# A change to a kernel

A Trainium2 kernel in Tile for eight cores. Each change is traced through the code before it is run; then its result is given, and at the end why.

## The inputs

From the reference program:

~~~python
kernel_name = 'mk_adj_preln_d4_adj_256_7b1ac9'
~~~

The reference program's inputs, by name, type and shape, before any split over the cores:

~~~text
x: bfloat16 [128, 128, 256]
adj: bfloat16 [128, 128]
L0_gnn_edge_bias: bfloat16 [128, 256]
L0_gnn_gate_weight: bfloat16 [256, 1]
L0_gnn_bias_gate: bfloat16 [128, 1]
L0_gnn_out_edge_bias: bfloat16 [128, 256]
L0_gnn_out_gate_weight: bfloat16 [256, 1]
L0_gnn_out_bias_gate: bfloat16 [128, 1]
L0_gnn_loop_gate: bfloat16 [256, 1]
L1_gnn_Wqkv: bfloat16 [256, 768]
L1_gnn_Wo: bfloat16 [256, 256]
L2_gnn_W1: bfloat16 [256, 512]
L2_gnn_W2: bfloat16 [512, 1024]
L2_gnn_W3: bfloat16 [1024, 256]
L3_gnn_W1: bfloat16 [512, 256]
L3_gnn_b1: bfloat16 [512]
L3_gnn_g1: bfloat16 [512]
L3_gnn_be1: bfloat16 [512]
L3_gnn_W2: bfloat16 [256, 512]
L3_gnn_b2: bfloat16 [256]
L3_gnn_g2: bfloat16 [256]
L3_gnn_be2: bfloat16 [256]
~~~

## The kernel

This version passes the check below.

~~~python
import concourse.bass as bass
import concourse.tile as tile
from concourse import mybir
from concourse.libnrt import PhysicalAddress, logical_to_physical_core_id
from concourse.replica_groups import get_dma_mask_from_physical
BF = mybir.dt.bfloat16
F32 = mybir.dt.float32
ALU = mybir.AluOpType
ACTF = mybir.ActivationFunctionType
AX = mybir.AxisListType
RG = [list(range(8))]
GB = 2
NG = 16 // GB
LA = 2
W = GB * 128
CPB = 512 // W
EPS = 1e-5
def input_shard_spec():
    return {"x": (("core_a", "core_b", "hbm"), None, None)}
def kernel(tc, ins, outs):
    nc = tc.nc
    x_in = ins["x"]
    out = outs[0]
    load = {"act": 0.0, "dve": 22000.0}
    def evict(dst, src, n, relu=False, eng=None, bf_src=False):
        ca = n / 1.2 + 51
        cd = n / 0.96 / (2 if bf_src else 1) + 65
        if eng is None:
            eng = "act" if load["act"] + ca <= load["dve"] + cd else "dve"
        if eng == "act":
            load["act"] += ca
            nc.scalar.activation(dst, src, ACTF.Relu if relu else ACTF.Copy)
        else:
            load["dve"] += cd
            if relu:
                nc.vector.tensor_scalar_max(dst, src, 0.0)
            else:
                nc.vector.tensor_copy(dst, src)
    cst = tc.alloc_tile_pool(name="cst", bufs=1)
    wp = tc.alloc_tile_pool(name="wp", bufs=1)
    xp = tc.alloc_tile_pool(name="xp", bufs=1)
    sm = tc.alloc_tile_pool(name="sm", bufs=4)
    wk = tc.alloc_tile_pool(name="wk", bufs=4)
    ps = tc.alloc_tile_pool(name="ps", bufs=1, space=bass.MemoryType.PSUM)
    banks = {"A": 3, "B": 2, "D": 2, "C": 1}
    def psf(name, tag="B"):
        return ps.tile([128, 512], F32, name=name, tag="ps" + tag, bufs=banks[tag])
    def psb(name, tag="B"):
        return ps.tile([128, 1024], BF, name=name, tag="ps" + tag, bufs=banks[tag])
    adj = cst.tile([128, 128], BF, name="adj")
    nc.sync.dma_start(out=adj[:], in_=ins["adj"][:, :])
    xg = []
    for g in range(NG):
        t = xp.tile([128, GB, 256], BF, name=f"x0_{g}")
        xg.append(t)
        src = x_in[g * GB:(g + 1) * GB, :, :].rearrange("b n d -> n b d")
        nc.sync.dma_start(out=t[:], in_=src)
        if g == 0:
            gw = cst.tile([128, 2, 3], BF, name="gw")
            for i, k in enumerate(["L0_gnn_gate_weight", "L0_gnn_out_gate_weight", "L0_gnn_loop_gate"]):
                nc.scalar.dma_start(out=gw[:, :, i:i + 1], in_=ins[k][:, :].rearrange("(k p) o -> p k o", p=128))
            gb = cst.tile([128, 3], BF, name="gb")
            nc.vector.memset(gb[:, 2:3], 0.0)
            nc.scalar.dma_start(out=gb[:, 0:1], in_=ins["L0_gnn_bias_gate"][:, :])
            nc.scalar.dma_start(out=gb[:, 1:2], in_=ins["L0_gnn_out_bias_gate"][:, :])
            eb = cst.tile([128, 2, 256], BF, name="eb")
            oeb = cst.tile([128, 2, 256], BF, name="oeb")
            for j in range(2):
                nc.scalar.dma_start(out=eb[:, j, :], in_=ins["L0_gnn_edge_bias"][:, :])
                nc.scalar.dma_start(out=oeb[:, j, :], in_=ins["L0_gnn_out_edge_bias"][:, :])
            wqkv = wp.tile([128, 2, 768], BF, name="wqkv")
            nc.sync.dma_start(out=wqkv[:], in_=ins["L1_gnn_Wqkv"][:, :].rearrange("(k p) n -> p k n", p=128))
            wo = wp.tile([128, 2, 256], BF, name="wo")
            nc.sync.dma_start(out=wo[:], in_=ins["L1_gnn_Wo"][:, :].rearrange("(k p) n -> p k n", p=128))
    w1 = wp.tile([128, 2, 512], BF, name="w1")
    nc.sync.dma_start(out=w1[:], in_=ins["L2_gnn_W1"][:, :].rearrange("(k p) n -> p k n", p=128))
    w2 = wp.tile([128, 4, 1024], BF, name="w2")
    nc.sync.dma_start(out=w2[:], in_=ins["L2_gnn_W2"][:, :].rearrange("(k p) n -> p k n", p=128))
    w3 = wp.tile([128, 8, 256], BF, name="w3")
    nc.sync.dma_start(out=w3[:], in_=ins["L2_gnn_W3"][:, :].rearrange("(k p) n -> p k n", p=128))
    f1 = wp.tile([128, 4, 256], BF, name="f1")
    nc.sync.dma_start(out=f1[:], in_=ins["L3_gnn_W1"][:, :].rearrange("(k p) n -> p k n", p=128))
    f2 = wp.tile([128, 2, 512], BF, name="f2")
    nc.sync.dma_start(out=f2[:], in_=ins["L3_gnn_W2"][:, :].rearrange("(k p) n -> p k n", p=128))
    gbe = cst.tile([128, 12], BF, name="gbe")
    for nm, o, w in (("L3_gnn_g1", 0, 4), ("L3_gnn_be1", 4, 4), ("L3_gnn_g2", 8, 2), ("L3_gnn_be2", 10, 2)):
        nc.scalar.dma_start(out=gbe[:, o:o + w], in_=ins[nm].rearrange("(c p) -> p c", p=128))
    identf = cst.tile([128, 128], F32, name="identf")
    nc.gpsimd.memset(identf[:], 0.0)
    nc.gpsimd.affine_select(out=identf[:], in_=identf[:], compare_op=ALU.not_equal, fill=1.0,
                            base=0, pattern=[[-1, 128]], channel_multiplier=1)
    ident = cst.tile([128, 128], BF, name="ident")
    nc.vector.tensor_copy(ident[:], identf[:])
    ones = cst.tile([128, 128], BF, name="ones")
    nc.vector.memset(ones[:], 1.0)
    mhalf = cst.tile([128, 8], F32, name="mhalf")
    nc.gpsimd.memset(mhalf[:], -0.5)
    gbef = cst.tile([128, 12], F32, name="gbef")
    nc.vector.tensor_copy(gbef[:], gbe[:])
    sel = {}
    for nj, w in ((8, 1.0 / 8.0), (4, 1.0 / (8 * 2048.0))):
        s = cst.tile([8 * nj, nj], F32, name=f"sel{nj}")
        nc.vector.tensor_reduce(
            out=s[:], in_=identf[:8 * nj, :8 * nj].rearrange("p (r j) -> p j r", j=nj), axis=AX.X, op=ALU.add)
        nc.vector.tensor_scalar_mul(s[:], s[:], w)
        sel[nj] = s
    def origin_times(a, b, name):
        m = cst.tile([128, 128], BF, name=name + "m")
        nc.vector.tensor_scalar(m[:], a, 0.0, None, op0=ALU.is_le)
        u = cst.tile([128, 128], BF, name=name + "u")
        nc.vector.scalar_tensor_tensor(out=u[:], in0=a, scalar=-1.0, in1=m[:], op0=ALU.add, op1=ALU.mult)
        r = cst.tile([128, 128], BF, name=name)
        nc.vector.scalar_tensor_tensor(out=r[:], in0=u[:], scalar=1.0, in1=b, op0=ALU.add, op1=ALU.mult)
        return r
    pt = psb("adjTp")
    nc.tensor.transpose(pt[:, 0:128], adj[:], ident[:])
    adjT = cst.tile([128, 128], BF, name="adjT")
    nc.vector.tensor_copy(adjT[:], pt[:, 0:128])
    ainT = origin_times(adjT[:], adjT[:], "ainT")
    aoutT = origin_times(adj[:], adjT[:], "aoutT")
    wT = cst.tile([128, 128], BF, name="wT")
    nc.vector.tensor_mul(wT[:], adjT[:], adjT[:])
    mask4 = cst.tile([128, 4, 128], BF, name="mask4")
    adj16 = cst.tile([128, 128], BF, name="adj16")
    nc.vector.tensor_scalar_mul(adj16[:], adj[:], 16.0)
    for j in range(4):
        nc.gpsimd.affine_select(out=mask4[:, j, :], in_=adj16[:], compare_op=ALU.is_ge, fill=-1e30,
                                base=0, pattern=[[-1, 128]], channel_multiplier=1)
    an = cst.tile([128, 128], F32, name="an")
    nc.vector.tensor_add(an[:], adj[:], identf[:])
    anT = cst.tile([128, 128], F32, name="anT")
    nc.vector.tensor_add(anT[:], adjT[:], identf[:])
    dg = cst.tile([128, 4], F32, name="dg")
    nc.vector.reduce_sum(out=dg[:, 0:1], in_=an[:], axis=AX.X)
    nc.vector.reduce_sum(out=dg[:, 1:2], in_=anT[:], axis=AX.X)
    dgs = cst.tile([128, 128], F32, name="dgs")
    nc.vector.tensor_mul(dgs[:], an[:], identf[:])
    nc.vector.reduce_sum(out=dg[:, 2:3], in_=dgs[:], axis=AX.X)
    nc.vector.tensor_add(dg[:, 0:1], dg[:, 0:1], dg[:, 1:2])
    nc.vector.tensor_sub(dg[:, 0:1], dg[:, 0:1], dg[:, 2:3])
    dinv = cst.tile([128, 1], F32, name="dinv")
    nc.gpsimd.tensor_tensor(dinv[:], dg[:, 0:1], mhalf[:, 0:1], ALU.pow)
    anb = cst.tile([128, 128], F32, name="anb")
    nc.vector.tensor_scalar_mul(anb[:], an[:], dinv[:])
    pt2 = psf("ahTp")
    nc.tensor.transpose(pt2[:, 0:128], anb[:], identf[:])
    ahT = cst.tile([128, 128], BF, name="ahT")
    nc.vector.tensor_scalar_mul(ahT[:], pt2[:, 0:128], dinv[:])
    wq3T = wp.tile([128, 2, 3, 256], BF, name="wq3T")
    for s in range(3):
        p = psb(f"wqT{s}")
        for jc in range(2):
            for kc in range(2):
                nc.tensor.transpose(p[:, jc * 256 + kc * 128: jc * 256 + kc * 128 + 128],
                                    wqkv[:, kc, s * 256 + jc * 128: s * 256 + jc * 128 + 128], ident[:])
        evict(wq3T[:, :, s, :], p[:, 0:512].rearrange("p (j c) -> p j c", j=2), 512, bf_src=True)
    amat = wp.tile([128, 2, 256], BF, name="amat")
    wvo = wp.tile([128, 2, 256], BF, name="wvo")
    pa = psf("pa")
    for cc in range(2):
        for jc in range(2):
            nc.tensor.matmul(pa[:, cc * 256:(cc + 1) * 256], lhsT=wq3T[:, jc, 0, cc * 128:(cc + 1) * 128],
                             rhs=wq3T[:, jc, 1, :], start=(jc == 0), stop=(jc == 1))
    evict(amat[:].rearrange("p a b -> p (a b)"), pa[:], 512)
    pv = psf("pv")
    for cc in range(2):
        for jc in range(2):
            nc.tensor.matmul(pv[:, cc * 256:(cc + 1) * 256], lhsT=wq3T[:, jc, 2, cc * 128:(cc + 1) * 128],
                             rhs=wo[:, jc, :], start=(jc == 0), stop=(jc == 1))
    evict(wvo[:].rearrange("p a b -> p (a b)"), pv[:], 512)
    f1T = wp.tile([128, 2, 512], BF, name="f1T")
    f2T = wp.tile([128, 4, 256], BF, name="f2T")
    def prep_l3():
        p = psb("f1Tp", "C")
        for dc in range(2):
            for hc in range(4):
                nc.tensor.transpose(p[:, dc * 512 + hc * 128: dc * 512 + hc * 128 + 128],
                                    f1[:, hc, dc * 128:(dc + 1) * 128], ident[:])
        evict(f1T[:].rearrange("p a b -> p (a b)"), p[:], 1024, bf_src=True)
        p = psb("f2Tp", "C")
        for hc in range(4):
            for oc in range(2):
                nc.tensor.transpose(p[:, hc * 256 + oc * 128: hc * 256 + oc * 128 + 128],
                                    f2[:, oc, hc * 128:(hc + 1) * 128], ident[:])
        evict(f2T[:].rearrange("p a b -> p (a b)"), p[:], 1024, bf_src=True)
    def layernorm_relu(x, nm):
        st = sm.tile([128, GB // 2, 2, 3], F32, name="st_" + nm, tag="st" + nm[0])
        for pr in range(GB // 2):
            nc.vector.bn_stats(out=st[:, pr, :, :].rearrange("p a b -> p (a b)"),
                               in_=x[:, 2 * pr:2 * pr + 2, :].rearrange("p b d -> p d b"))
            load["dve"] += 600
        ve = sm.tile([128, GB], F32, name="ve_" + nm, tag="ve" + nm[0])
        nc.gpsimd.tensor_scalar(ve[:], st[:].rearrange("p a b c -> p (a b) c")[:, :, 2], 1.0 / 256.0, EPS,
                                op0=ALU.mult, op1=ALU.add)
        rs = sm.tile([128, GB], F32, name="rs_" + nm, tag="rs" + nm[0])
        nc.gpsimd.tensor_tensor(rs[:], ve[:], mhalf[:, 0:GB], ALU.pow)
        h = wk.tile([128, GB, 256], BF, name="h_" + nm, tag="h" + nm[0])
        for b in range(GB):
            nc.vector.tensor_scalar(h[:, b, :], x[:, b, :], st[:, b // 2, b % 2, 1:2], rs[:, b:b + 1],
                                    op0=ALU.subtract, op1=ALU.mult)
        nc.vector.tensor_scalar_max(h[:], h[:], 0.0)
        load["dve"] += GB * 252 + GB * 67 + 65
        return h
    def transpose_h(h, nm, pst="B"):
        p = psb("hTp_" + nm, pst)
        pv_ = p[:, 0:2 * W].rearrange("p (c b n) -> p c b n", c=2, b=GB)
        for b in range(GB):
            for c in range(2):
                nc.tensor.transpose(pv_[:, c, b, :], h[:, b, c * 128:(c + 1) * 128], ident[:])
        hT = wk.tile([128, 2, W], BF, name="hT_" + nm, tag="hT" + nm[0])
        evict(hT[:].rearrange("p c n -> p (c n)"), p[:, 0:2 * W], 2 * W, bf_src=True)
        return hT
    def agg_T(h, mT, nch, nm, tag, pst):
        r = wk.tile([128, nch, W], BF, name="ag_" + nm, tag=tag)
        for c0 in range(0, nch, CPB):
            p = psf("agp_" + nm, pst)
            for c in range(c0, c0 + CPB):
                for b in range(GB):
                    o = (c - c0) * W + b * 128
                    nc.tensor.matmul(p[:, o:o + 128], lhsT=h[:, b, c * 128:(c + 1) * 128], rhs=mT[:],
                                     start=True, stop=True)
            evict(r[:, c0:c0 + CPB, :].rearrange("p c n -> p (c n)"), p[:], 512)
        return r
    def linear_T(dst, wgt, src, nk, nm, pst, relu=False, hook=None):
        nm_ = dst.shape[1]
        for m0 in range(0, nm_, CPB):
            p = psf(nm, pst)
            for m in range(m0, m0 + CPB):
                o = (m - m0) * W
                for k in range(nk):
                    nc.tensor.matmul(p[:, o:o + W], lhsT=wgt[:, k, m * 128:(m + 1) * 128], rhs=src[:, k, :],
                                     start=(k == 0), stop=(k == nk - 1))
            if hook:
                hook(m0, p)
            if CPB == 1:
                evict(dst[:, m0, :], p[:], 512, relu=relu)
            else:
                evict(dst[:, m0:m0 + CPB, :], p[:].rearrange("p (c n) -> p c n", c=CPB), 512, relu=relu)
    h3T = xp.tile([128, 4, NG * W], BF, name="h3T")
    bst = cst.tile([128, 2, NG, 2, 3], F32, name="bst")
    def layer0(g, x):
        h = layernorm_relu(x, f"a{g}")
        hT = transpose_h(h, f"a{g}")
        pg = psf(f"pg{g}")
        for b in range(GB):
            o = pg[:, b * 4:b * 4 + 3]
            for k in range(2):
                nc.tensor.matmul(o, lhsT=hT[:, k, b * 128:(b + 1) * 128], rhs=gw[:, k, :], start=(k == 0), stop=False)
            nc.tensor.matmul(o, lhsT=ident[:], rhs=gb[:], start=False, stop=True)
        gt = sm.tile([128, GB, 3], F32, name=f"gt{g}", tag="gt")
        nc.scalar.activation(gt[:], pg[:, 0:4 * GB].rearrange("p (b f) -> p b f", f=4)[:, :, 0:3], ACTF.Tanh, scale=0.5)
        gs = sm.tile([128, GB, 3], F32, name=f"gs{g}", tag="gs")
        nc.gpsimd.tensor_scalar(gs[:], gt[:], 0.5, 0.5, op0=ALU.mult, op1=ALU.add)
        u = wk.tile([128, GB, 256], BF, name=f"u{g}", tag="u")
        for pr in range(GB // 2):
            pin = psf(f"pin{g}")
            nc.tensor.matmul(pin[:], lhsT=ainT[:], rhs=h[:, 2 * pr:2 * pr + 2, :].rearrange("p b d -> p (b d)"),
                             start=True, stop=False)
            nc.tensor.matmul(pin[:], lhsT=ident[:], rhs=eb[:].rearrange("p b d -> p (b d)"), start=False, stop=True)
            pou = psf(f"pou{g}")
            nc.tensor.matmul(pou[:], lhsT=aoutT[:], rhs=h[:, 2 * pr:2 * pr + 2, :].rearrange("p b d -> p (b d)"),
                             start=True, stop=False)
            nc.tensor.matmul(pou[:], lhsT=ident[:], rhs=oeb[:].rearrange("p b d -> p (b d)"), start=False, stop=True)
            for b in (2 * pr, 2 * pr + 1):
                q = (b % 2) * 256
                nc.vector.tensor_scalar_mul(u[:, b, :], h[:, b, :], gs[:, b, 2:3])
                nc.vector.scalar_tensor_tensor(out=u[:, b, :], in0=pin[:, q:q + 256], scalar=gs[:, b, 0:1],
                                               in1=u[:, b, :], op0=ALU.mult, op1=ALU.add)
                nc.vector.scalar_tensor_tensor(out=u[:, b, :], in0=pou[:, q:q + 256], scalar=gs[:, b, 1:2],
                                               in1=u[:, b, :], op0=ALU.mult, op1=ALU.add)
        nc.vector.scalar_tensor_tensor(out=x[:], in0=u[:], scalar=0.0, in1=x[:], op0=ALU.max, op1=ALU.add)
        load["dve"] += GB * (192 + 392 * 2) + GB * 267 + 65
    def layer1(g, x):
        h = layernorm_relu(x, f"b{g}")
        hT = transpose_h(h, f"b{g}", "D")
        tT = wk.tile([128, 2, W], BF, name=f"tT{g}", tag="tT")
        linear_T(tT, amat, hT, 2, f"tTp{g}", "D")
        sc = psf(f"sc{g}", "D")
        nc.tensor.matmul(sc[:, 0:W], lhsT=ident[:], rhs=mask4[:, 0:GB, :].rearrange("p b s -> p (b s)"),
                         start=True, stop=False)
        for b in range(GB):
            for k in range(2):
                nc.tensor.matmul(sc[:, b * 128:(b + 1) * 128], lhsT=tT[:, k, b * 128:(b + 1) * 128],
                                 rhs=hT[:, k, b * 128:(b + 1) * 128], start=False, stop=(b == GB - 1 and k == 1))
        v = wk.tile([128, GB, 256], BF, name=f"v{g}", tag="v")
        for pr in range(GB // 2):
            p = psf(f"vp{g}", "D")
            for j in range(2):
                b = 2 * pr + j
                for k in range(2):
                    nc.tensor.matmul(p[:, j * 256:(j + 1) * 256], lhsT=hT[:, k, b * 128:(b + 1) * 128],
                                     rhs=wvo[:, k, :], start=(k == 0), stop=(k == 1))
            evict(v[:, 2 * pr:2 * pr + 2, :].rearrange("p b d -> p (b d)"), p[:], 512)
        mx = sm.tile([128, GB], F32, name=f"mx{g}", tag="mx")
        nc.vector.tensor_reduce(out=mx[:], in_=sc[:, 0:W].rearrange("p (b s) -> p b s", b=GB), axis=AX.X, op=ALU.max)
        nb = sm.tile([128, GB], F32, name=f"nb{g}", tag="nb")
        nc.vector.tensor_scalar_mul(nb[:], mx[:], -1.0 / 16.0)
        p_ = wk.tile([128, GB, 128], BF, name=f"p{g}", tag="p")
        rsum = sm.tile([128, GB], F32, name=f"rsum{g}", tag="rsum")
        for b in range(GB):
            nc.scalar.activation(p_[:, b, :], sc[:, b * 128:(b + 1) * 128], ACTF.Exp, bias=nb[:, b:b + 1],
                                 scale=1.0 / 16.0, accum_out=rsum[:, b:b + 1])
        load["act"] += GB * 344
        rinv = sm.tile([128, GB], F32, name=f"rinv{g}", tag="rinv")
        nc.vector.reciprocal(rinv[:], rsum[:])
        pp = psb(f"pTp{g}", "D")
        for b in range(GB):
            nc.tensor.transpose(pp[:, b * 128:(b + 1) * 128], p_[:, b, :], ident[:])
        pT = wk.tile([128, W], BF, name=f"pT{g}", tag="pT")
        evict(pT[:], pp[:, 0:W], W, bf_src=True)
        for pr in range(GB // 2):
            py = psf(f"py{g}", "D")
            for j in range(2):
                b = 2 * pr + j
                nc.tensor.matmul(py[:, j * 256:(j + 1) * 256], lhsT=pT[:, b * 128:(b + 1) * 128], rhs=v[:, b, :],
                                 start=True, stop=True)
            for j in range(2):
                b = 2 * pr + j
                nc.vector.scalar_tensor_tensor(out=x[:, b, :], in0=py[:, j * 256:(j + 1) * 256],
                                               scalar=rinv[:, b:b + 1], in1=x[:, b, :], op0=ALU.mult, op1=ALU.add)
        load["dve"] += GB * 133 + 265 + GB * 392
    def layer2(g, x):
        h = layernorm_relu(x, f"c{g}")
        aT = agg_T(h, wT, 2, f"c{g}", "aTc", "A")
        h1 = wk.tile([128, GB, 512], BF, name=f"h1_{g}", tag="h1")
        for b in range(GB):
            p = psf(f"h1p{g}", "A")
            for k in range(2):
                nc.tensor.matmul(p[:], lhsT=aT[:, k, b * 128:(b + 1) * 128], rhs=w1[:, k, :],
                                 start=(k == 0), stop=(k == 1))
            evict(h1[:, b, :], p[:], 512, relu=True)
        a2 = agg_T(h1, wT, 4, f"d{g}", "a2", "A")
        h2T = wk.tile([128, 8, W], BF, name=f"h2T{g}", tag="h2T")
        linear_T(h2T, w2, a2, 4, f"h2p{g}", "A", relu=True)
        su = wk.tile([128, GB, 256], BF, name=f"su{g}", tag="su")
        for pr in range(GB // 2):
            p = psf(f"sup{g}", "A")
            for j in range(2):
                b = 2 * pr + j
                for k in range(8):
                    nc.tensor.matmul(p[:, j * 256:(j + 1) * 256], lhsT=h2T[:, k, b * 128:(b + 1) * 128],
                                     rhs=w3[:, k, :], start=(k == 0), stop=(k == 7))
            evict(su[:, 2 * pr:2 * pr + 2, :].rearrange("p b d -> p (b d)"), p[:], 512)
        for pr in range(GB // 2):
            p = psf(f"x3p{g}", "A")
            sl = slice(2 * pr, 2 * pr + 2)
            nc.tensor.matmul(p[:], lhsT=wT[:], rhs=su[:, sl, :].rearrange("p b d -> p (b d)"), start=True, stop=True)
            nc.vector.tensor_add(x[:, sl, :].rearrange("p b d -> p (b d)"), p[:],
                                 x[:, sl, :].rearrange("p b d -> p (b d)"))
            load["dve"] += 600
    def layer3a(g, x):
        h = layernorm_relu(x, f"d{g}")
        aT = agg_T(h, ahT, 2, f"e{g}", "aTe", "C")
        def stats(m, p):
            nc.vector.bn_stats(out=bst[:, m // 2, g, :, :].rearrange("p c s -> p (c s)"),
                               in_=p[:].rearrange("p (c n) -> p n c", c=2))
            load["dve"] += 600
        linear_T(h3T[:, :, g * W:(g + 1) * W], f1T, aT, 2, f"h3p{g}", "C", hook=stats)
    for g in range(LA):
        layer0(g, xg[g])
        layer1(g, xg[g])
    for g in range(NG + 1):
        if g == 1:
            prep_l3()
        if g >= 1:
            layer3a(g - 1, xg[g - 1])
        if g + LA < NG:
            layer0(g + LA, xg[g + LA])
            layer1(g + LA, xg[g + LA])
        if g < NG:
            layer2(g, xg[g])
    x3s = xg
    def exchange(st, nj, nm):
        p = psf("xp_" + nm)
        nc.tensor.transpose(p[:nj, 0:128], st, identf[:])
        mine = sm.tile([nj, 128], F32, name="mine_" + nm)
        nc.vector.tensor_copy(mine[:], p[:nj, 0:128])
        recv = sm.tile([8 * nj, 128], F32, name="recv_" + nm)
        with tc.collective(replica_groups=RG, shared_outs=[recv[:]], sems=1) as cc:
            inc = cc.remote_dma_broadcast_einops(recv[:], mine[:], remote_sem=cc.sems[0],
                                                 repeat="R j f -> S (R j) f")
            cc.wait_inc(cc.sems[0], inc, acquire=[recv[:]])
        p2 = psf("xq_" + nm)
        nc.tensor.matmul(p2[:, 0:nj], lhsT=recv[:], rhs=sel[nj][:], start=True, stop=True)
        r = sm.tile([128, nj], F32, name="tot_" + nm)
        nc.vector.tensor_copy(r[:], p2[:, 0:nj])
        return r
    def affine(mean, ex2, gam, bet, w, nm):
        v = sm.tile([128, w], F32, name="v_" + nm)
        nc.vector.tensor_mul(v[:], mean, mean)
        nc.vector.tensor_sub(v[:], ex2, v[:])
        nc.vector.tensor_scalar(v[:], v[:], 0.0, EPS, op0=ALU.max, op1=ALU.add)
        r = sm.tile([128, w], F32, name="r_" + nm)
        nc.gpsimd.tensor_tensor(r[:], v[:], mhalf[:, 0:w], ALU.pow)
        s = sm.tile([128, w], F32, name="s_" + nm)
        nc.vector.tensor_mul(s[:], r[:], gam)
        t = sm.tile([128, w], F32, name="t_" + nm)
        nc.vector.tensor_mul(t[:], mean, s[:])
        nc.vector.tensor_sub(t[:], bet, t[:])
        return s, t
    mv = sm.tile([128, 4, 2], F32, name="mv")
    for m in range(4):
        nc.vector.bn_aggr(out=mv[:, m, :], in_=bst[:, m // 2, :, m % 2, :])
    st1 = sm.tile([128, 2, 4], F32, name="st1")
    nc.vector.tensor_copy(st1[:, 0, :], mv[:, :, 0])
    sq1 = sm.tile([128, 4], F32, name="sq1")
    nc.vector.tensor_mul(sq1[:], mv[:, :, 0], mv[:, :, 0])
    nc.vector.tensor_add(st1[:, 1, :], mv[:, :, 1], sq1[:])
    tot1 = exchange(st1[:].rearrange("p a b -> p (a b)"), 8, "bn1")
    s1, t1 = affine(tot1[:, 0:4], tot1[:, 4:8], gbef[:, 0:4], gbef[:, 4:8], 4, "bn1")
    hb = h3T
    osb = xp.tile([128, 16, 2, 130], BF, name="osb")
    nc.gpsimd.memset(osb[:, :, :, 128:130], 1.0)
    gram = [psf("gram0", "D"), psf("gram1", "D")]
    for q in range(8):
        sl = slice(q * 256, (q + 1) * 256)
        for m in range(4):
            if m % 2 == 0:
                nc.scalar.activation(hb[:, m, sl], h3T[:, m, sl], ACTF.Relu, bias=t1[:, m:m + 1], scale=s1[:, m:m + 1])
            else:
                nc.vector.tensor_scalar(h3T[:, m, sl], h3T[:, m, sl], s1[:, m:m + 1], t1[:, m:m + 1],
                                        op0=ALU.mult, op1=ALU.add)
                nc.vector.tensor_scalar_max(hb[:, m, sl], h3T[:, m, sl], 0.0)
        p = psf(f"op{q}", "AB"[q % 2])
        for j in range(2):
            b = 2 * q + j
            for k in range(4):
                nc.tensor.matmul(p[:, j * 256:(j + 1) * 256], lhsT=hb[:, k, b * 128:(b + 1) * 128],
                                 rhs=f2T[:, k, :], start=(k == 0), stop=(k == 3))
        if q % 2 == 0:
            nc.scalar.copy(osb[:, 2 * q:2 * q + 2, :, 0:128], p[:].rearrange("p (b c f) -> p b c f", b=2, c=2))
        else:
            nc.vector.tensor_copy(osb[:, 2 * q:2 * q + 2, :, 0:128], p[:].rearrange("p (b c f) -> p b c f", b=2, c=2))
        for b in (2 * q, 2 * q + 1):
            for c in range(2):
                nc.tensor.matmul(gram[c][:, 0:129], lhsT=osb[:, b, c, 0:128], rhs=osb[:, b, c, 0:129],
                                 start=(b == 0), stop=(b == 15))
    st2 = sm.tile([128, 4], F32, name="st2")
    for c in range(2):
        nc.vector.tensor_copy(st2[:, c:c + 1], gram[c][:, 128:129])
        dgm = sm.tile([128, 128], F32, name="dgm", tag="dgm")
        nc.vector.scalar_tensor_tensor(out=dgm[:], in0=gram[c][:, 0:128], scalar=1.0, in1=identf[:],
                                       op0=ALU.mult, op1=ALU.mult, accum_out=st2[:, 2 + c:3 + c])
    tot2 = exchange(st2[:], 4, "bn2")
    s2, t2 = affine(tot2[:, 0:2], tot2[:, 2:4], gbef[:, 8:10], gbef[:, 10:12], 2, "bn2")
    pst = psf("pst")
    for i, v in enumerate((s2, t2)):
        for c in range(2):
            d = sm.tile([128, 128], BF, name="dst", tag="dst")
            nc.vector.tensor_scalar_mul(d[:], ident[:], v[:, c:c + 1])
            nc.tensor.matmul(pst[:, i * 256 + c * 128:i * 256 + c * 128 + 128], lhsT=ones[:], rhs=d[:],
                             start=True, stop=True)
    stb = sm.tile([128, 2, 256], BF, name="stb")
    nc.scalar.copy(stb[:].rearrange("p a b -> p (a b)"), pst[:])
    ysb = xp.tile([128, 16, 256], BF, name="ysb")
    sw = stb[:, 0, :].rearrange("p (c f) -> p c f", c=2)
    for b in range(16):
        g, j = divmod(b, GB)
        ob = osb[:, b, :, 0:128]
        nc.vector.tensor_mul(ob, ob, sw)
        xb = x3s[g][:, j, :]
        nc.vector.tensor_add(xb, xb, stb[:, 1, :])
        nc.vector.tensor_add(ysb[:, b, :].rearrange("p (c f) -> p c f", c=2), xb.rearrange("p (c f) -> p c f", c=2), ob)
    wk.release()
    fin = tc.alloc_tile_pool(name="fin", bufs=1)
    NC = 4
    every = fin.tile([128, NC, 7, 1024], BF, name="every")
    with tc.collective(replica_groups=RG, shared_outs=[every[:]], sems=NC) as cc:
        for arm in tc.SwitchCoreId([mybir.EngineType.Pool, mybir.EngineType.SP], n=128):
            rank = arm.logical % 8
            base = arm.logical - rank
            phys = [logical_to_physical_core_id(base + r) for r in range(8)]
            masks = [get_dma_mask_from_physical(phys[r], phys[0]) for r in range(8)]
            if rank != 0:
                pa = PhysicalAddress.from_phys(phys[0])
                for g in range(NC):
                    cc.remote_dma(every[:, g, rank - 1, :], ysb[:, g * 4:g * 4 + 4, :].rearrange("p b d -> p (b d)"),
                                  remote_sem=cc.sems[g], pid=pa.pnc, routing_id=pa.rid, dma_engine_mask=masks[rank])
            else:
                cc.wait_entry_barrier(synchronizes=[])
                inc = sum(m.bit_count() for m in masks[1:])
                for g in range(NC):
                    nc.sync.dma_start(out=out[g * 4:(g + 1) * 4, :, :].rearrange("b n d -> n b d"),
                                      in_=ysb[:, g * 4:(g + 1) * 4, :])
                for g in range(NC):
                    cc.wait_inc(cc.sems[g], inc, acquire=[every[:, g, :, :]])
                    for r in range(1, 8):
                        nc.sync.dma_start(
                            out=out[r * 16 + g * 4:r * 16 + (g + 1) * 4, :, :].rearrange("b n d -> n b d"),
                            in_=every[:, g, r - 1, :].rearrange("p (b d) -> p b d", b=4))
    fin.release()
    ps.release()
    sm.release()
    xp.release()
    wp.release()
    cst.release()
~~~

## The check

Each version is built for the chip and then run in the instruction-level simulator with its race detector on. The run must end, and the outputs must be finite and agree with the reference within bounds. A version can fail by a data race, a semaphore race, a deadlock, NaN or inf, wrong values, a read of memory that it has not written, or a refusal by the build. The simulator fills memory that was never written with NaN and refuses most reads of bytes that still belong to an earlier tile. Tile gives a tile its slot at its first write; tiles of one tag take their slots in the order in which the code first writes them, while other ready work may be reordered; a deadlock over slots is found when the kernel is built. The race detector takes semaphore waits and drains, with what follows from them, as order. Queue order serves between TensorE's matmuls and transposes, except in the row-tile case below; on another engine it does not order a compute instruction's write after an earlier compute instruction's read, whatever the distance. It also counts as data races, when nothing orders them, two engines on one PSUM bank and 32-partition quadrant, reads included; two matmuls from different row tiles of one tiling mode into one bank and quadrant; and two Pool instructions in which different Q7 cores both read or both write the same 16 partitions, the cores being counted from each operand's start partition. A wait on an engine's compute instruction covers its earlier compute instructions. Most reads of SBUF or PSUM bytes last written under another tensor's name are refused, padding included.

## Change 1, to the kernel above

~~~diff
--- before.py
+++ after.py
@@ -42,49 +42,49 @@
     sm = tc.alloc_tile_pool(name="sm", bufs=4)
     wk = tc.alloc_tile_pool(name="wk", bufs=4)
     ps = tc.alloc_tile_pool(name="ps", bufs=1, space=bass.MemoryType.PSUM)
-    banks = {"A": 3, "B": 2, "D": 2, "C": 1}
+    banks = {"A": 3, "B": 3, "C": 2}
     def psf(name, tag="B"):
         return ps.tile([128, 512], F32, name=name, tag="ps" + tag, bufs=banks[tag])
     def psb(name, tag="B"):
         return ps.tile([128, 1024], BF, name=name, tag="ps" + tag, bufs=banks[tag])
-    adj = cst.tile([128, 128], BF, name="adj")
-    nc.sync.dma_start(out=adj[:], in_=ins["adj"][:, :])
     xg = []
-    for g in range(NG):
+    def load_x(g):
         t = xp.tile([128, GB, 256], BF, name=f"x0_{g}")
         xg.append(t)
-        src = x_in[g * GB:(g + 1) * GB, :, :].rearrange("b n d -> n b d")
-        nc.sync.dma_start(out=t[:], in_=src)
-        if g == 0:
-            gw = cst.tile([128, 2, 3], BF, name="gw")
-            for i, k in enumerate(["L0_gnn_gate_weight", "L0_gnn_out_gate_weight", "L0_gnn_loop_gate"]):
-                nc.scalar.dma_start(out=gw[:, :, i:i + 1], in_=ins[k][:, :].rearrange("(k p) o -> p k o", p=128))
-            gb = cst.tile([128, 3], BF, name="gb")
-            nc.vector.memset(gb[:, 2:3], 0.0)
-            nc.scalar.dma_start(out=gb[:, 0:1], in_=ins["L0_gnn_bias_gate"][:, :])
-            nc.scalar.dma_start(out=gb[:, 1:2], in_=ins["L0_gnn_out_bias_gate"][:, :])
-            eb = cst.tile([128, 2, 256], BF, name="eb")
-            oeb = cst.tile([128, 2, 256], BF, name="oeb")
-            for j in range(2):
-                nc.scalar.dma_start(out=eb[:, j, :], in_=ins["L0_gnn_edge_bias"][:, :])
-                nc.scalar.dma_start(out=oeb[:, j, :], in_=ins["L0_gnn_out_edge_bias"][:, :])
-            wqkv = wp.tile([128, 2, 768], BF, name="wqkv")
-            nc.sync.dma_start(out=wqkv[:], in_=ins["L1_gnn_Wqkv"][:, :].rearrange("(k p) n -> p k n", p=128))
-            wo = wp.tile([128, 2, 256], BF, name="wo")
-            nc.sync.dma_start(out=wo[:], in_=ins["L1_gnn_Wo"][:, :].rearrange("(k p) n -> p k n", p=128))
-    w1 = wp.tile([128, 2, 512], BF, name="w1")
-    nc.sync.dma_start(out=w1[:], in_=ins["L2_gnn_W1"][:, :].rearrange("(k p) n -> p k n", p=128))
-    w2 = wp.tile([128, 4, 1024], BF, name="w2")
-    nc.sync.dma_start(out=w2[:], in_=ins["L2_gnn_W2"][:, :].rearrange("(k p) n -> p k n", p=128))
-    w3 = wp.tile([128, 8, 256], BF, name="w3")
-    nc.sync.dma_start(out=w3[:], in_=ins["L2_gnn_W3"][:, :].rearrange("(k p) n -> p k n", p=128))
-    f1 = wp.tile([128, 4, 256], BF, name="f1")
-    nc.sync.dma_start(out=f1[:], in_=ins["L3_gnn_W1"][:, :].rearrange("(k p) n -> p k n", p=128))
-    f2 = wp.tile([128, 2, 512], BF, name="f2")
-    nc.sync.dma_start(out=f2[:], in_=ins["L3_gnn_W2"][:, :].rearrange("(k p) n -> p k n", p=128))
+        nc.sync.dma_start(out=t[:], in_=x_in[g * GB:(g + 1) * GB, :, :].rearrange("b n d -> n b d"))
+    def load_w(name, key, k, n):
+        t = wp.tile([128, k, n], BF, name=name)
+        nc.sync.dma_start(out=t[:], in_=ins[key][:, :].rearrange("(k p) n -> p k n", p=128))
+        return t
+    load_x(0)
+    adj = cst.tile([128, 128], BF, name="adj")
+    nc.scalar.dma_start(out=adj[:], in_=ins["adj"][:, :])
+    gw = cst.tile([128, 2, 3], BF, name="gw")
+    gb = cst.tile([128, 3], BF, name="gb")
+    nc.vector.memset(gb[:, 2:3], 0.0)
+    for i, k in enumerate(["L0_gnn_gate_weight", "L0_gnn_out_gate_weight", "L0_gnn_loop_gate"]):
+        nc.scalar.dma_start(out=gw[:, :, i:i + 1], in_=ins[k][:, :].rearrange("(k p) o -> p k o", p=128))
+    nc.gpsimd.dma_start(out=gb[:, 0:1], in_=ins["L0_gnn_bias_gate"][:, :])
+    nc.gpsimd.dma_start(out=gb[:, 1:2], in_=ins["L0_gnn_out_bias_gate"][:, :])
+    eb = cst.tile([128, 2, 256], BF, name="eb")
+    nc.scalar.dma_start(out=eb[:, 0, :], in_=ins["L0_gnn_edge_bias"][:, :])
+    nc.scalar.dma_start(out=eb[:, 1, :], in_=ins["L0_gnn_out_edge_bias"][:, :])
+    load_x(1)
+    wqkv = load_w("wqkv", "L1_gnn_Wqkv", 2, 768)
+    wo = load_w("wo", "L1_gnn_Wo", 2, 256)
+    load_x(2)
+    w1 = load_w("w1", "L2_gnn_W1", 2, 512)
+    load_x(3)
+    w2 = load_w("w2", "L2_gnn_W2", 4, 1024)
+    w3 = load_w("w3", "L2_gnn_W3", 8, 256)
+    load_x(4)
+    f1 = load_w("f1", "L3_gnn_W1", 4, 256)
+    f2 = load_w("f2", "L3_gnn_W2", 2, 512)
+    for g in range(5, NG):
+        load_x(g)
     gbe = cst.tile([128, 12], BF, name="gbe")
     for nm, o, w in (("L3_gnn_g1", 0, 4), ("L3_gnn_be1", 4, 4), ("L3_gnn_g2", 8, 2), ("L3_gnn_be2", 10, 2)):
-        nc.scalar.dma_start(out=gbe[:, o:o + w], in_=ins[nm].rearrange("(c p) -> p c", p=128))
+        nc.sync.dma_start(out=gbe[:, o:o + w], in_=ins[nm].rearrange("(c p) -> p c", p=128))
     identf = cst.tile([128, 128], F32, name="identf")
     nc.gpsimd.memset(identf[:], 0.0)
     nc.gpsimd.affine_select(out=identf[:], in_=identf[:], compare_op=ALU.not_equal, fill=1.0,
@@ -95,15 +95,6 @@
     nc.vector.memset(ones[:], 1.0)
     mhalf = cst.tile([128, 8], F32, name="mhalf")
     nc.gpsimd.memset(mhalf[:], -0.5)
-    gbef = cst.tile([128, 12], F32, name="gbef")
-    nc.vector.tensor_copy(gbef[:], gbe[:])
-    sel = {}
-    for nj, w in ((8, 1.0 / 8.0), (4, 1.0 / (8 * 2048.0))):
-        s = cst.tile([8 * nj, nj], F32, name=f"sel{nj}")
-        nc.vector.tensor_reduce(
-            out=s[:], in_=identf[:8 * nj, :8 * nj].rearrange("p (r j) -> p j r", j=nj), axis=AX.X, op=ALU.add)
-        nc.vector.tensor_scalar_mul(s[:], s[:], w)
-        sel[nj] = s
     def origin_times(a, b, name):
         m = cst.tile([128, 128], BF, name=name + "m")
         nc.vector.tensor_scalar(m[:], a, 0.0, None, op0=ALU.is_le)
@@ -120,32 +111,12 @@
     aoutT = origin_times(adj[:], adjT[:], "aoutT")
     wT = cst.tile([128, 128], BF, name="wT")
     nc.vector.tensor_mul(wT[:], adjT[:], adjT[:])
-    mask4 = cst.tile([128, 4, 128], BF, name="mask4")
+    mask4 = cst.tile([128, GB, 128], BF, name="mask4")
     adj16 = cst.tile([128, 128], BF, name="adj16")
     nc.vector.tensor_scalar_mul(adj16[:], adj[:], 16.0)
-    for j in range(4):
+    for j in range(GB):
         nc.gpsimd.affine_select(out=mask4[:, j, :], in_=adj16[:], compare_op=ALU.is_ge, fill=-1e30,
                                 base=0, pattern=[[-1, 128]], channel_multiplier=1)
-    an = cst.tile([128, 128], F32, name="an")
-    nc.vector.tensor_add(an[:], adj[:], identf[:])
-    anT = cst.tile([128, 128], F32, name="anT")
-    nc.vector.tensor_add(anT[:], adjT[:], identf[:])
-    dg = cst.tile([128, 4], F32, name="dg")
-    nc.vector.reduce_sum(out=dg[:, 0:1], in_=an[:], axis=AX.X)
-    nc.vector.reduce_sum(out=dg[:, 1:2], in_=anT[:], axis=AX.X)
-    dgs = cst.tile([128, 128], F32, name="dgs")
-    nc.vector.tensor_mul(dgs[:], an[:], identf[:])
-    nc.vector.reduce_sum(out=dg[:, 2:3], in_=dgs[:], axis=AX.X)
-    nc.vector.tensor_add(dg[:, 0:1], dg[:, 0:1], dg[:, 1:2])
-    nc.vector.tensor_sub(dg[:, 0:1], dg[:, 0:1], dg[:, 2:3])
-    dinv = cst.tile([128, 1], F32, name="dinv")
-    nc.gpsimd.tensor_tensor(dinv[:], dg[:, 0:1], mhalf[:, 0:1], ALU.pow)
-    anb = cst.tile([128, 128], F32, name="anb")
-    nc.vector.tensor_scalar_mul(anb[:], an[:], dinv[:])
-    pt2 = psf("ahTp")
-    nc.tensor.transpose(pt2[:, 0:128], anb[:], identf[:])
-    ahT = cst.tile([128, 128], BF, name="ahT")
-    nc.vector.tensor_scalar_mul(ahT[:], pt2[:, 0:128], dinv[:])
     wq3T = wp.tile([128, 2, 3, 256], BF, name="wq3T")
     for s in range(3):
         p = psb(f"wqT{s}")
@@ -170,7 +141,36 @@
     evict(wvo[:].rearrange("p a b -> p (a b)"), pv[:], 512)
     f1T = wp.tile([128, 2, 512], BF, name="f1T")
     f2T = wp.tile([128, 4, 256], BF, name="f2T")
+    ahT = cst.tile([128, 128], BF, name="ahT")
+    gbef = cst.tile([128, 12], F32, name="gbef")
+    sel = {}
     def prep_l3():
+        an = cst.tile([128, 128], F32, name="an")
+        nc.vector.tensor_add(an[:], adj[:], identf[:])
+        anT = cst.tile([128, 128], F32, name="anT")
+        nc.vector.tensor_add(anT[:], adjT[:], identf[:])
+        dg = cst.tile([128, 4], F32, name="dg")
+        nc.vector.reduce_sum(out=dg[:, 0:1], in_=an[:], axis=AX.X)
+        nc.vector.reduce_sum(out=dg[:, 1:2], in_=anT[:], axis=AX.X)
+        dgs = cst.tile([128, 128], F32, name="dgs")
+        nc.vector.tensor_mul(dgs[:], an[:], identf[:])
+        nc.vector.reduce_sum(out=dg[:, 2:3], in_=dgs[:], axis=AX.X)
+        nc.vector.tensor_add(dg[:, 0:1], dg[:, 0:1], dg[:, 1:2])
+        nc.vector.tensor_sub(dg[:, 0:1], dg[:, 0:1], dg[:, 2:3])
+        dinv = cst.tile([128, 1], F32, name="dinv")
+        nc.gpsimd.tensor_tensor(dinv[:], dg[:, 0:1], mhalf[:, 0:1], ALU.pow)
+        anb = cst.tile([128, 128], F32, name="anb")
+        nc.vector.tensor_scalar_mul(anb[:], an[:], dinv[:])
+        pt2 = psf("ahTp", "C")
+        nc.tensor.transpose(pt2[:, 0:128], anb[:], identf[:])
+        nc.vector.tensor_scalar_mul(ahT[:], pt2[:, 0:128], dinv[:])
+        nc.vector.tensor_copy(gbef[:], gbe[:])
+        for nj, w in ((8, 1.0 / 8.0), (4, 1.0 / (8 * 2048.0))):
+            s = cst.tile([8 * nj, nj], F32, name=f"sel{nj}")
+            nc.vector.tensor_reduce(
+                out=s[:], in_=identf[:8 * nj, :8 * nj].rearrange("p (r j) -> p j r", j=nj), axis=AX.X, op=ALU.add)
+            nc.vector.tensor_scalar_mul(s[:], s[:], w)
+            sel[nj] = s
         p = psb("f1Tp", "C")
         for dc in range(2):
             for hc in range(4):
@@ -220,6 +220,7 @@
                     nc.tensor.matmul(p[:, o:o + 128], lhsT=h[:, b, c * 128:(c + 1) * 128], rhs=mT[:],
                                      start=True, stop=True)
             evict(r[:, c0:c0 + CPB, :].rearrange("p c n -> p (c n)"), p[:], 512)
+            yield
         return r
     def linear_T(dst, wgt, src, nk, nm, pst, relu=False, hook=None):
         nm_ = dst.shape[1]
@@ -236,10 +237,12 @@
                 evict(dst[:, m0, :], p[:], 512, relu=relu)
             else:
                 evict(dst[:, m0:m0 + CPB, :], p[:].rearrange("p (c n) -> p c n", c=CPB), 512, relu=relu)
+            yield
     h3T = xp.tile([128, 4, NG * W], BF, name="h3T")
     bst = cst.tile([128, 2, NG, 2, 3], F32, name="bst")
     def layer0(g, x):
         h = layernorm_relu(x, f"a{g}")
+        yield
         hT = transpose_h(h, f"a{g}")
         pg = psf(f"pg{g}")
         for b in range(GB):
@@ -252,15 +255,18 @@
         gs = sm.tile([128, GB, 3], F32, name=f"gs{g}", tag="gs")
         nc.gpsimd.tensor_scalar(gs[:], gt[:], 0.5, 0.5, op0=ALU.mult, op1=ALU.add)
         u = wk.tile([128, GB, 256], BF, name=f"u{g}", tag="u")
+        yield
         for pr in range(GB // 2):
             pin = psf(f"pin{g}")
             nc.tensor.matmul(pin[:], lhsT=ainT[:], rhs=h[:, 2 * pr:2 * pr + 2, :].rearrange("p b d -> p (b d)"),
                              start=True, stop=False)
-            nc.tensor.matmul(pin[:], lhsT=ident[:], rhs=eb[:].rearrange("p b d -> p (b d)"), start=False, stop=True)
+            for j in range(2):
+                nc.tensor.matmul(pin[:, j * 256:(j + 1) * 256], lhsT=ident[:], rhs=eb[:, 0, :], start=False, stop=(j == 1))
             pou = psf(f"pou{g}")
             nc.tensor.matmul(pou[:], lhsT=aoutT[:], rhs=h[:, 2 * pr:2 * pr + 2, :].rearrange("p b d -> p (b d)"),
                              start=True, stop=False)
-            nc.tensor.matmul(pou[:], lhsT=ident[:], rhs=oeb[:].rearrange("p b d -> p (b d)"), start=False, stop=True)
+            for j in range(2):
+                nc.tensor.matmul(pou[:, j * 256:(j + 1) * 256], lhsT=ident[:], rhs=eb[:, 1, :], start=False, stop=(j == 1))
             for b in (2 * pr, 2 * pr + 1):
                 q = (b % 2) * 256
                 nc.vector.tensor_scalar_mul(u[:, b, :], h[:, b, :], gs[:, b, 2:3])
@@ -272,44 +278,49 @@
         load["dve"] += GB * (192 + 392 * 2) + GB * 267 + 65
     def layer1(g, x):
         h = layernorm_relu(x, f"b{g}")
-        hT = transpose_h(h, f"b{g}", "D")
+        yield
+        hT = transpose_h(h, f"b{g}", "B")
+        yield
         tT = wk.tile([128, 2, W], BF, name=f"tT{g}", tag="tT")
-        linear_T(tT, amat, hT, 2, f"tTp{g}", "D")
-        sc = psf(f"sc{g}", "D")
+        yield from linear_T(tT, amat, hT, 2, f"tTp{g}", "B")
+        sc = psf(f"sc{g}", "B")
         nc.tensor.matmul(sc[:, 0:W], lhsT=ident[:], rhs=mask4[:, 0:GB, :].rearrange("p b s -> p (b s)"),
                          start=True, stop=False)
         for b in range(GB):
             for k in range(2):
                 nc.tensor.matmul(sc[:, b * 128:(b + 1) * 128], lhsT=tT[:, k, b * 128:(b + 1) * 128],
                                  rhs=hT[:, k, b * 128:(b + 1) * 128], start=False, stop=(b == GB - 1 and k == 1))
+        mx = sm.tile([128, GB], F32, name=f"mx{g}", tag="mx")
+        nc.vector.tensor_reduce(out=mx[:], in_=sc[:, 0:W].rearrange("p (b s) -> p b s", b=GB), axis=AX.X, op=ALU.max)
+        nb = sm.tile([128, GB], F32, name=f"nb{g}", tag="nb")
+        nc.vector.tensor_scalar_mul(nb[:], mx[:], -1.0 / 16.0)
+        p_ = wk.tile([128, GB, 128], BF, name=f"p{g}", tag="p")
+        rsum = sm.tile([128, GB], F32, name=f"rsum{g}", tag="rsum")
+        for b in range(GB):
+            nc.scalar.activation(p_[:, b, :], sc[:, b * 128:(b + 1) * 128], ACTF.Exp, bias=nb[:, b:b + 1],
+                                 scale=1.0 / 16.0, accum_out=rsum[:, b:b + 1])
+        load["act"] += GB * 344
+        rinv = sm.tile([128, GB], F32, name=f"rinv{g}", tag="rinv")
+        nc.vector.reciprocal(rinv[:], rsum[:])
+        yield
         v = wk.tile([128, GB, 256], BF, name=f"v{g}", tag="v")
         for pr in range(GB // 2):
-            p = psf(f"vp{g}", "D")
+            p = psf(f"vp{g}", "B")
             for j in range(2):
                 b = 2 * pr + j
                 for k in range(2):
                     nc.tensor.matmul(p[:, j * 256:(j + 1) * 256], lhsT=hT[:, k, b * 128:(b + 1) * 128],
                                      rhs=wvo[:, k, :], start=(k == 0), stop=(k == 1))
             evict(v[:, 2 * pr:2 * pr + 2, :].rearrange("p b d -> p (b d)"), p[:], 512)
-        mx = sm.tile([128, GB], F32, name=f"mx{g}", tag="mx")
-        nc.vector.tensor_reduce(out=mx[:], in_=sc[:, 0:W].rearrange("p (b s) -> p b s", b=GB), axis=AX.X, op=ALU.max)
-        nb = sm.tile([128, GB], F32, name=f"nb{g}", tag="nb")
-        nc.vector.tensor_scalar_mul(nb[:], mx[:], -1.0 / 16.0)
-        p_ = wk.tile([128, GB, 128], BF, name=f"p{g}", tag="p")
-        rsum = sm.tile([128, GB], F32, name=f"rsum{g}", tag="rsum")
-        for b in range(GB):
-            nc.scalar.activation(p_[:, b, :], sc[:, b * 128:(b + 1) * 128], ACTF.Exp, bias=nb[:, b:b + 1],
-                                 scale=1.0 / 16.0, accum_out=rsum[:, b:b + 1])
-        load["act"] += GB * 344
-        rinv = sm.tile([128, GB], F32, name=f"rinv{g}", tag="rinv")
-        nc.vector.reciprocal(rinv[:], rsum[:])
-        pp = psb(f"pTp{g}", "D")
+        yield
+        pp = psb(f"pTp{g}", "B")
         for b in range(GB):
             nc.tensor.transpose(pp[:, b * 128:(b + 1) * 128], p_[:, b, :], ident[:])
         pT = wk.tile([128, W], BF, name=f"pT{g}", tag="pT")
         evict(pT[:], pp[:, 0:W], W, bf_src=True)
+        yield
         for pr in range(GB // 2):
-            py = psf(f"py{g}", "D")
+            py = psf(f"py{g}", "B")
             for j in range(2):
                 b = 2 * pr + j
                 nc.tensor.matmul(py[:, j * 256:(j + 1) * 256], lhsT=pT[:, b * 128:(b + 1) * 128], rhs=v[:, b, :],
@@ -321,7 +332,8 @@
         load["dve"] += GB * 133 + 265 + GB * 392
     def layer2(g, x):
         h = layernorm_relu(x, f"c{g}")
-        aT = agg_T(h, wT, 2, f"c{g}", "aTc", "A")
+        yield
+        aT = yield from agg_T(h, wT, 2, f"c{g}", "aTc", "A")
         h1 = wk.tile([128, GB, 512], BF, name=f"h1_{g}", tag="h1")
         for b in range(GB):
             p = psf(f"h1p{g}", "A")
@@ -329,9 +341,10 @@
                 nc.tensor.matmul(p[:], lhsT=aT[:, k, b * 128:(b + 1) * 128], rhs=w1[:, k, :],
                                  start=(k == 0), stop=(k == 1))
             evict(h1[:, b, :], p[:], 512, relu=True)
-        a2 = agg_T(h1, wT, 4, f"d{g}", "a2", "A")
+        yield
+        a2 = yield from agg_T(h1, wT, 4, f"d{g}", "a2", "A")
         h2T = wk.tile([128, 8, W], BF, name=f"h2T{g}", tag="h2T")
-        linear_T(h2T, w2, a2, 4, f"h2p{g}", "A", relu=True)
+        yield from linear_T(h2T, w2, a2, 4, f"h2p{g}", "A", relu=True)
         su = wk.tile([128, GB, 256], BF, name=f"su{g}", tag="su")
         for pr in range(GB // 2):
             p = psf(f"sup{g}", "A")
@@ -340,7 +353,10 @@
                 for k in range(8):
                     nc.tensor.matmul(p[:, j * 256:(j + 1) * 256], lhsT=h2T[:, k, b * 128:(b + 1) * 128],
                                      rhs=w3[:, k, :], start=(k == 0), stop=(k == 7))
+                if j == 0:
+                    yield
             evict(su[:, 2 * pr:2 * pr + 2, :].rearrange("p b d -> p (b d)"), p[:], 512)
+            yield
         for pr in range(GB // 2):
             p = psf(f"x3p{g}", "A")
             sl = slice(2 * pr, 2 * pr + 2)
@@ -350,25 +366,44 @@
             load["dve"] += 600
     def layer3a(g, x):
         h = layernorm_relu(x, f"d{g}")
-        aT = agg_T(h, ahT, 2, f"e{g}", "aTe", "C")
-        def stats(m, p):
-            nc.vector.bn_stats(out=bst[:, m // 2, g, :, :].rearrange("p c s -> p (c s)"),
-                               in_=p[:].rearrange("p (c n) -> p n c", c=2))
+        yield
+        aT = yield from agg_T(h, ahT, 2, f"e{g}", "aTe", "C")
+        for m0 in range(0, 4, 2):
+            p = psf(f"h3p{g}", "C")
+            for m in (m0, m0 + 1):
+                for k in range(2):
+                    nc.tensor.matmul(p[:, (m - m0) * W:(m - m0 + 1) * W], lhsT=f1T[:, k, m * 128:(m + 1) * 128],
+                                     rhs=aT[:, k, :], start=(k == 0), stop=(k == 1))
+            dst = h3T[:, m0:m0 + 2, g * W:(g + 1) * W]
+            evict(dst, p[:].rearrange("p (c n) -> p c n", c=2), 512, eng="act")
+            nc.vector.bn_stats(out=bst[:, m0 // 2, g, :, :].rearrange("p c s -> p (c s)"),
+                               in_=dst.rearrange("p c n -> p n c"))
             load["dve"] += 600
-        linear_T(h3T[:, :, g * W:(g + 1) * W], f1T, aT, 2, f"h3p{g}", "C", hook=stats)
-    for g in range(LA):
-        layer0(g, xg[g])
-        layer1(g, xg[g])
-    for g in range(NG + 1):
-        if g == 1:
+            yield
+    streams = {}
+    def step(kind, g, n=1):
+        if not 0 <= g < NG:
+            return
+        if (kind, g) not in streams:
+            streams[kind, g] = {"0": layer0, "1": layer1, "2": layer2, "3": layer3a}[kind](g, xg[g])
+        for _ in range(n):
+            next(streams[kind, g], None)
+    period = [
+        ("2", 0), ("2", 1), ("1", 2), ("3", -1), ("0", 3),
+        ("2", 0), ("1", 2),
+        ("2", 0), ("2", 1), ("1", 2), ("1", 2), ("0", 3),
+        ("2", 0), ("2", 1), ("3", -1), ("1", 2), ("0", 3),
+        ("2", 0), ("3", -1), ("1", 2), ("2", 1),
+        ("2", 0), ("2", 1), ("3", -1), ("1", 3),
+        ("2", 0),
+    ]
+    for g in range(-3, NG + 1):
+        if g == 0:
             prep_l3()
-        if g >= 1:
-            layer3a(g - 1, xg[g - 1])
-        if g + LA < NG:
-            layer0(g + LA, xg[g + LA])
-            layer1(g + LA, xg[g + LA])
-        if g < NG:
-            layer2(g, xg[g])
+        for kind, o in period:
+            step(kind, g + o)
+    for k, v in streams.items():
+        assert next(v, "end") == "end", k
     x3s = xg
     def exchange(st, nj, nm):
         p = psf("xp_" + nm)
@@ -411,7 +446,7 @@
     hb = h3T
     osb = xp.tile([128, 16, 2, 130], BF, name="osb")
     nc.gpsimd.memset(osb[:, :, :, 128:130], 1.0)
-    gram = [psf("gram0", "D"), psf("gram1", "D")]
+    gram = [psf("gram0", "B"), psf("gram1", "B")]
     for q in range(8):
         sl = slice(q * 256, (q + 1) * 256)
         for m in range(4):
@@ -421,7 +456,7 @@
                 nc.vector.tensor_scalar(h3T[:, m, sl], h3T[:, m, sl], s1[:, m:m + 1], t1[:, m:m + 1],
                                         op0=ALU.mult, op1=ALU.add)
                 nc.vector.tensor_scalar_max(hb[:, m, sl], h3T[:, m, sl], 0.0)
-        p = psf(f"op{q}", "AB"[q % 2])
+        p = psf(f"op{q}", "AC"[q % 2])
         for j in range(2):
             b = 2 * q + j
             for k in range(4):
~~~

### Trace

1. Hunks in the diff's order.
 a. `banks`: A 3, B 3, C 2; tag D goes.
 b. Loads: `load_x`, `load_w`, a new order; `adj` on the scalar queue, the `gb` columns on gpsimd, `gbe` on sync; `eb` holds both biases, `oeb` goes.
 c. `mask4` shrinks to [128, GB, 128]; the `an`…`ahT` chain, `gbef` and `sel` move into `prep_l3`, with `ahTp` on tag C.
 d. `agg_T`, `linear_T` and the four layers become generators.
 e. `layer0` adds the biases by half-bank matmuls; `layer1` uses tag B, and its softmax precedes `v`.
 f. `layer3a` is written out: evict on ACT, then `bn_stats` from `h3T`.
 g. `period` and `step` drive the streams; `prep_l3` runs at g = 0.
 h. `gram` goes to B, and `op{q}` alternates A and C.

2. Banks. 3+3+2 = 8 banks of 2 KiB, which is all of PSUM in the Trainium skill's page on PSUM. No `"D"` remains: `layer1` and `gram` say "B", and `op` says `"AC"[q % 2]`. No KeyError arises.

3. Loads. Are all of `xg[0..7]` there, in order? `load_x(0)` to `load_x(4)` appear in sequence, then `range(5, NG)` gives 5, 6, 7. Default tags follow the given name, as `x0_{g}` in a bufs=1 pool already requires, so `load_w`'s tiles get separate slots. All of `wqkv`, `wo`, `w1`, `w2`, `w3`, `f1`, `f2` are assigned with k·128 rows matching the old shapes. `gb`: the memset fills column 2, and the DMAs fill columns 0 and 1, so all 3 are written and the bytes are disjoint. The DMA from gpsimd has equal dtypes and an SBUF target, legal on SWDGE. Closed.

4. `eb`. Rows `eb[:, 0, :]` and `eb[:, 1, :]` are each written by one DMA. `pin` receives a 512-column matmul with `start=True`, then two with `start=False` over columns 0:256 and 256:512. Could the halves overwrite? The first matmul sets the written bits of all 512 columns, and neither half has start, so both add. `stop` falls only on j = 1, and `last_mm` has no effect in the Trainium skill's page on PSUM. `pou` is alike with row 1. Results equal the old duplicate-bias form.

5. `prep_l3`. Who needs its outputs, and when? `ahT`, `f1T` are read by `layer3a`, first stepped with group 0 at g = 1; `f2T`, `sel` and `gbef` are read after the loop. `prep_l3` is called once at g = 0. It writes the outer tiles by slicing and fills the dict `sel` in place, so no local shadowing occurs. Its inputs `gbe`, `mhalf`, `identf`, `adjT` were written above. C sees `ahTp`, `f1Tp`, `f2Tp` one at a time, each emptied before the next but one. `mask4` is read only at `0:GB`. Closed.

6. Step counts, since a short stream leaves work undone.
 layer0: 2 yields, 3 segments; `("0", 3)` occurs 3 times.
 layer1: yields after LN, after hT, one in `linear_T` (`dst.shape[1]` is 2 and CPB is 2), after `rinv`, `v`, `pT`: 6 yields, 7 segments. `("1", 2)` occurs 6 times and `("1", 3)` once: 7.
 layer2: LN 1, agg 1, h1 1, agg over 4 chunks 2, linear over 8 chunks 4, `su` 2: 11 yields, 12 segments. `("2", 0)` occurs 7 times, `("2", 1)` 5 times: 12.
 layer3a: LN 1, agg 1, two `m0` trips 2: 4 yields, and the fifth segment is empty. `("3", -1)` occurs 4 times, which does all the work; the final `next(v, "end")` runs the empty segment and returns "end". The assert holds.

7. Order among layers on `x`. Group 0: layer0 has its three steps at g = -3, then `("1", 3)` takes layer1's LN in the same period, after the third `("0", 3)`. layer1's other six run at g = -2. layer2 starts by `("2", 1)` at g = -1 and ends by the seventh `("2", 0)` at g = 0; layer3a(0) runs at g = 1. Middle group 4: periods 1, 2, 3–4, 5. Last group 7: layer0 at 4, layer1 ends at 5, layer2 at 6–7, layer3a at g = 8, inside `range(-3, NG + 1)`. Out-of-range groups return in `step`. So each layer's writes of `x` precede the next layer's reads in code order, and Tile orders the rest.

8. Return values and missed generators. `aT = yield from agg_T(...)` receives `r`. Does a call without `yield from` remain? `linear_T` is called in layer1 and layer2, `agg_T` twice in layer2 and once in layer3a, all with it. Nothing is silently skipped.

9. Slots in PSUM: does code order ever need more live tiles than banks? A: only `sup` lives across a yield (layer2 steps 10 to 11). Between the fifth and sixth `("2", 0)` there is one `("2", 1)`, which is step 4 of the next group, with one `agp` tile. That is 2 of 3. B: no tile crosses a yield; `pin` and `pou` are 2. `hTp` and `pg` close inside layer0's second segment. C: one per segment. No cycle over banks follows, since code order itself fits.

10. Slots in `wk` and `sm`, 4 each. layer2 of g and g+1 overlap: `hc`, `aTc`, `h1`, `a2`, `h2T` have at most 2 live. `hb` has at most 2, because group g+3's LN comes after group g+2's last `("1", 2)`. `gs` and `ha` have one or two. `st`, `ve`, `rs` are used up within one segment. Deadlock does not follow.

11. `layer3a` statistics. `dst` is [128, 2, 256], and "p c n -> p n c" interleaves the two chunks so even elements are chunk m0 and odd m0+1; that is what `bst[:, m // 2, :, m % 2, :]` reads back. 512 elements go in and 6 come out, the layout of `layernorm_relu`. The input is bf16 in SBUF, written by ACT's evict just above under the same name `h3T`. Statistics now come from rounded values; over 2048 elements per core that is a change far below bf16's own error. One fewer reader of the PSUM bank also removes an ACT/DVE pairing there.

12. `layer1` reorder. `sc` is read by `tensor_reduce`, then by Exp through `nb`; both finish in its segment. `v`, `pT`, `rinv` are written before `py`'s use. Nothing reads early.

13. Tail. `xp_bn1` and `xq_bn1` use B before `gram` is first written; then the two `gram` tiles hold 2 of B's 3 while `op` uses A and C. `xp_bn2` follows `st2`, which reads both grams. `pst` finds a free slot. SBUF shrinks (`oeb`, half of `mask4`), so no space sum is called for. The remote exchange is untouched.

14. Weighing. The riskiest new access is the interleaved `x` and bank use under `period`; the counts 3, 7, 12, 4 with the closing assert settle completeness, and `("2", 1)` beginning one period after layer1's end settles order. No fault was found; the forecast is a pass, with some remaining doubt about the scheduler's reordering.

Verdict before the run: it passes the check (chance of passing: 89 in 100).

### Result

The version passed the check.

## Why change 1 passed

A near version read memory that it had not written, or went out of bounds:

~~~text
concourse.bass_interp.WorkerFailure: Worker process crashed during simulation: 1 (exit code 1), 2 (exit code 1), 4 (exit code 1), 5 (exit code 1), 6 (exit code 1), 7 (exit code 1), 8 (exit code 1)
Worker 1 raised RuntimeError: Attempt to read data for sbuf tensor gb_117 (id: 9) accessed memory that's partially uninitialized
(The other workers' errors are in this exception's `raised`, and on stderr.)
~~~

From that version to this one:

~~~diff
--- before.py
+++ after.py
@@ -62,4 +62,5 @@
     gw = cst.tile([128, 2, 3], BF, name="gw")
     gb = cst.tile([128, 3], BF, name="gb")
+    nc.vector.memset(gb[:, 2:3], 0.0)
     for i, k in enumerate(["L0_gnn_gate_weight", "L0_gnn_out_gate_weight", "L0_gnn_loop_gate"]):
         nc.scalar.dma_start(out=gw[:, :, i:i + 1], in_=ins[k][:, :].rearrange("(k p) o -> p k o", p=128))
~~~

One place to break is the third column of `gb`. The rewritten load block fills `gb[:, 0:1]` and `gb[:, 1:2]` by DMA, and the kernel loads no bias for the loop gate. `layer0` nevertheless reads all three columns: `nc.tensor.matmul(o, lhsT=ident[:], rhs=gb[:], start=False, stop=True)`. The line `nc.vector.memset(gb[:, 2:3], 0.0)` writes the remaining column, so the loop gate gains a bias of 0.

The near version differs only by lacking that memset, and its run stopped with "Attempt to read data for sbuf tensor gb_117 (id: 9) accessed memory that's partially uninitialized". The message names the tensor but not the reader; it is that matmul, since no other line of the kernel reads `gb`. The deciding rule comes from the check's text and the message: every byte that a matmul reads must have been written. The kernel before the change had the same memset beside its `gb` loads, and change 1 keeps it while moving the block.

The new schedule holds as well: `period` gives 3, 7, 12 and 4 steps to the four layers, enough for 3, 7 and 12 segments and for `layer3a`'s four working segments. The closing `assert next(v, "end") == "end", k` fails if a stream has more than one segment left; a single one left over it would run itself.

On a chip. No chip run of this version is shown, and a pass in the simulator leaves that open.

The trace in hindsight. The forecast was right. Step 3 decided it: "the memset fills column 2, and the DMAs fill columns 0 and 1, so all 3 are written", which is exactly what the near version lacks; the step did not quote the reader, `rhs=gb[:]`. Steps 6, 7 and 9 recount correctly: 2, 6, 11 and 4 yields, and `sup` live from layer2's step 10 to 11 with one `agp` tile between. Step 3 also inferred from `x0_{g}` that the given name separates the slots of `load_x` and `load_w`; the pass settles that doubt in the simulator, together with the doubt left open about scheduler reordering.

To carry over. When a load block is rewritten, set the columns each DMA and memset fills against the full slice a later matmul reads, and keep the memset for any column that has no input.
